# A change to a kernel

A Trainium2 kernel in raw Bass. Each change is traced through the code before it is run; then its result is given, and at the end why.

## The inputs

The reference program's inputs, by name, type and shape:

~~~text
x: float32 [4, 512, 128]
ctx_1024: float32 [4, 32, 128]
mask_Bx1xSxS2_ik1: int32 [4, 1, 512, 32]
g_xattn: float32 [4]
g_ffn: float32 [4]
L0_xattn_Wq: float32 [128, 128]
L0_xattn_bq: float32 [128]
L0_xattn_Wk: float32 [128, 128]
L0_xattn_bk: float32 [128]
L0_xattn_Wv: float32 [128, 128]
L0_xattn_bv: float32 [128]
L0_xattn_Wo: float32 [128, 128]
L0_xattn_bo: float32 [128]
L0_ffn_ln_scale: float32 [128]
L0_ffn_ln_bias: float32 [128]
L0_ffn_gate_w: float32 [8, 128]
L0_ffn_Wg: float32 [8, 128, 256]
L0_ffn_Wu: float32 [8, 128, 256]
L0_ffn_Wd: float32 [8, 256, 128]
L0_ffn_sWg: float32 [128, 256]
L0_ffn_sWu: float32 [128, 256]
L0_ffn_sWd: float32 [256, 128]
L1_xattn_ln1_g: float32 [128]
L1_xattn_ln1_b: float32 [128]
L1_xattn_ln2_g: float32 [128]
L1_xattn_ln2_b: float32 [128]
L1_xattn_Wq: float32 [128, 128]
L1_xattn_Wk: float32 [128, 128]
L1_xattn_Wv: float32 [128, 128]
L1_xattn_Wfc: float32 [128, 128]
L1_ffn_router_w: float32 [128, 8]
L1_ffn_w1: float32 [8, 128, 512]
L1_ffn_w2: float32 [8, 512, 128]
L1_ffn_bias: float32 [1, 1, 128]
L2_xattn_Wv: float32 [8, 8]
L2_xattn_Wk: float32 [8, 8]
L2_xattn_Wq: float32 [8, 8]
L2_xattn_Wout: float32 [128, 128]
L2_xattn_bout: float32 [128]
L2_ffn_router_w: float32 [8, 128]
L2_ffn_expert_bias: float32 [8]
L2_ffn_w1: float32 [8, 256, 128]
L2_ffn_w3: float32 [8, 256, 128]
L2_ffn_w2: float32 [8, 128, 256]
L2_ffn_sw1: float32 [2, 256, 128]
L2_ffn_sw3: float32 [2, 256, 128]
L2_ffn_sw2: float32 [2, 128, 256]
L3_xattn_Wq: float32 [128, 128]
L3_xattn_bq: float32 [128]
L3_xattn_Wv: float32 [128, 128]
L3_xattn_bv: float32 [128]
L3_ffn_Wr: float32 [128, 8]
L3_ffn_W1: float32 [8, 128, 512]
L3_ffn_b1: float32 [8, 512]
L3_ffn_W2: float32 [8, 512, 128]
L3_ffn_b2: float32 [8, 128]
~~~

## The kernel

This version passes the check below. Parts that the changes do not touch are left out, as marked.

~~~python
import concourse.bass as bass
from concourse import mybir
from contextlib import ExitStack
F32 = mybir.dt.float32
BF16 = mybir.dt.bfloat16
I32 = mybir.dt.int32
U32 = mybir.dt.uint32
ALU = mybir.AluOpType
ACT = mybir.ActivationFunctionType
AX = mybir.AxisListType
P = 128
B, S, D, KEYS = 4, 512, 128, 32
TOK = B * S
NTILE = TOK // P
NG = B
GT = S // P
HEADS, HD = 16, 8
HC = P // KEYS
NC = HEADS // HC
VW = HC * HD + HC
E = 8
EPS = 1e-5
LAYERS = 4
# ... lines 24 to 38 left out
def flamingo(nc, x_d, ctx_d, mask_d, cols_d, rows_d, attnw_d, small_d, w1_d, w2_d, b1_d, b2_d, out_d):
    ctx = ExitStack()
    with ctx:
# ... lines 42 to 46 left out
        ctx_sb = sb("ctx_sb", [P, D])
        ctxn = sb("ctxn", [P, D])
        ctxT = sb("ctxT", [P, P])
        ctxTn = sb("ctxTn", [P, P])
        ctxR = sb("ctxR", [P, 2, B, HC, KEYS])
        cols = sb("cols", [P, 10 + 4 * E])
        rows = sb("rows", [P, 5 * P + 8 + 8])
        attnw = sb("attnw", [P, 11, P])
        small = sb("small", [P, 3, HD])
        blockw = sb("blockw", [P, 3, P])
# ... lines 57 to 66 left out
        kblk = sb("kblk", [P, B, HEADS, KEYS])
        vblk = sb("vblk", [P, B, NC, VW])
        v3 = sb("v3", [KEYS, B, D])
# ... lines 70 to 72 left out
        prob = sb("prob", [P, 2, HEADS, KEYS])
        probT = sb("probT", [P, 2, NC, P])
# ... lines 75 to 78 left out
        stat = sb("stat", [P, 2 * GT, 6])
        mv = sb("mv", [P, 2 * GT, 2])
        rstd = sb("rstd", [P, 2 * GT])
# ... lines 82 to 85 left out
        router0 = sb("router0", [P, E])
        router0_b = sb("router0_b", [P, E])
        mx = sb("mx", [P, 2, HEADS])
        rinv = sb("rinv", [P, 2, HEADS])
        maskT = sb("maskT", [KEYS, TOK], BF16)
        every = sb("every", [KEYS, HEADS, KEYS], BF16)
        xfT = sb("xfT", [P, TOK])
        mask_i = xfT[0:KEYS, :].bitcast(I32)
# ... lines 94 to 101 left out
        place = sb("place", [P, GT, 2, E])
# ... lines 103 to 129 left out
        lgs = place[:, :, 0, :]
        ysb = xn2
        row = sb("row", [P, TURN], U32)
        ident = sb("ident", [P, P])
        headmask = sb("headmask", [P, HEADS])
        chunkmask = sb("chunkmask", [P, HC])
        before = sb("before", [P, P], BF16)
        onesb = sb("onesb", [P, P], BF16)
        ones = sb("ones", [1, P])
# ... lines 139 to 149 left out
        bank = [ctx.enter_context(nc.psum_tensor(f"bank{i}", [P, 512], F32)) for i in range(8)]
        slots = nc.dram_tensor("slots", [E * REGION, ROW], F32, kind="Internal").ap()
        slots1 = nc.dram_tensor("slots1", [SEG * CAP, ROW], F32, kind="Internal").ap()
        result = nc.dram_tensor("result", [2 * TOK, D], F32, kind="Internal").ap()
        C = {n: cols[:, i:i + 1] for i, n in enumerate(
            ["bq0", "bk0", "ln1_g", "ln1_b", "ln2_g", "ln2_b", "ffn_g", "ffn_b", "bq3", "bv3"])}
        router = [cols[:, 10 + E * l:10 + E * (l + 1)] for l in range(LAYERS)]
        R = {n: i * P for i, n in enumerate(["bv0", "bo0", "bo2", "bv3", "ffn1"])}
        ebias = rows[:, 5 * P:5 * P + E]
        gates = rows[:, 5 * P + E:5 * P + E + 8]
        WQ = [attnw[:, 0, :], attnw[:, 4, :], blockw[:, 0, :], attnw[:, 9, :]]
        WK = [attnw[:, 1, :], attnw[:, 5, :], blockw[:, 1, :], attnw[:, 10, :]]
        WV = [attnw[:, 2, :], attnw[:, 6, :], blockw[:, 2, :], attnw[:, 10, :]]
        WO = [attnw[:, 3, :], attnw[:, 7, :], attnw[:, 8, :], None]
        SCALE = [HD ** -0.5, HD ** -0.5, D ** -0.5, 1.0]
        ld_ctx = sem("ld_ctx")
        ld_x = sem("ld_x")
        ld_more_x = sem("ld_more_x")
        ld_small = sem("ld_small")
        ld_attn = sem("ld_attn")
        ld_mask = sem("ld_mask")
        ld_heads = sem("ld_heads")
# ... lines 172 to 174 left out
        blk_done = sem("blk_done")
        tg_done = sem("tg_done")
        names = [
            "c_stat", "c_root", "c_norm", "c_t", "c_T", "c_k", "c_kT", "c_v", "c_blk",
# ... lines 179 to 187 left out
        Z = {n: sem(n) for n in names}
# ... lines 189 to 201 left out
            return 16 * sum(len(range(q, TILES[i], n)) for i in range(l))
        def g_at(l, g):
            return l * NG + g
# ... lines 205 to 219 stand in the diff
        FIRST_PART = [20, 0, 24, 0]
        AHEAD = [4, 0, 2, 0]
        LATE_AT = [[], [], [-12] * 4 + [-11] * 3 + [-6] * 2 + [-5], []]
# ... lines 223 to 235 left out
        def last_step(l):
            return int(max(AT[l]["place"], AT[l]["scatter"] + 3) + 0.5) + PERIOD[l] * (NG - 1)
        def walk(l, tile, pieces, part=None):
            for s in range(int(min(AT[l].values())) - 1, last_step(l) + 1):
# ... lines 240 to 246 left out
                if part is not None and l and NSH[l - 1]:
                    for at, (g, i) in zip(LATE_AT[l - 1], late_parts(l - 1)):
                        if at == s:
# ... lines 250 to 265 left out
        def steps(tiles, step, engine=None):
# ... lines 267 to 270 left out
                step(s, e)
                e.pop(s - 2, None)
        block = ctx.enter_context(nc.Block())
# ... lines 274 to 283 stand in the diff
            sp.dma_start(attnw[:, 4:], attnw_d[:, 4:]).then_inc(ld_attn, 16)
            sp.dma_start(w1[0][:], w1_d[0]).then_inc(ld_w[0], 16)
            sp.dma_start(w2[0][:, 0:(E + 1) * 2], w2_d[0]).then_inc(ld_w[0], 16)
            sp.wait_ge(const, 1)
            sp.dma_start(slots1.rearrange("(t p) d -> p t d", p=P),
                         zeros[:].unsqueeze(1).to_broadcast([P, SEG * CAP // P, ROW])).then_inc(zero_done, 16)
            for h in range(HEADS):
                sp.dma_start(small[h * HD:(h + 1) * HD], small_d).then_inc(ld_heads, 16)
            for l in (1, 2):
                sp.dma_start(w1[l][:], w1_d[l]).then_inc(ld_w[l], 16)
                sp.dma_start(w2[l][:], w2_d[l]).then_inc(ld_w[l], 16)
            for l in range(LAYERS):
                src = slots1 if l == 1 else slots
                if l != 1:
                    npad = sum(1 for i in range(l + 1) if i != 1)
                    sp.wait_ge(Z["m_pad"], npad)
                    for r in numbers(mybir.EngineType.SP, pad_r, 0, E, E * REGION - P):
                        sp.dma_start(slots[bass.ds(r, P), :], zeros[:]).then_inc(padded, 16)
                    sp.wait_ge(padded, 16 * E * npad)
                else:
                    sp.wait_ge(zero_done, 16)
                sp.wait_ge(scat[l], 16 * TOPK[l] * NTILE)
                sp.wait_ge(Z["m_tab"], l + 1)
                base = tile_base(l)
                def load(s, r):
                    q = s % RING
                    if s >= RING:
                        sp.wait_ge(Z["t_x"], s + (base - RING + 1))
                        sp.wait_ge(Z["t_id"], s + (base - RING + 1))
                    sp.dma_start(xg[:, q, :], src[bass.ds(r, P), :]).then_inc(filled[q], 16)
# ... lines 314 to 318 left out
                for s in range(0, n, RING):
                    for i, r in enumerate(starts(s, min(RING, n - s))):
                        load(s + i, r)
                for q in range(RING):
                    sp.wait_ge(put[q], ring_base(l + 1, q))
                for g in range(NG):
                    for k in range(TOPK[l]):
                        r0 = k * TOK + g * S
                        sp.dma_start(pay[:, k, g * GT:(g + 1) * GT, 0:D],
                                     result[r0:r0 + S, :].rearrange("(t p) d -> p t d", p=P)).then_inc(back[g], 16)
                if l == 0:
                    sp.dma_start(w1[3][:, 0:E], w1_d[3]).then_inc(ld_w[3], 16)
                    sp.wait_ge(Z["s_y"], NG)
                    sp.dma_start(w2[3][:, 0:4 * E], w2_d[3]).then_inc(ld_w[3], 16)
                if l == 1:
                    sp.dma_start(b1[:], b1_d).then_inc(ld_w[3], 16)
                    sp.dma_start(b2, b2_d.to_broadcast([P, E * D])).then_inc(ld_w[3], 16)
            for g in range(NG):
                sp.wait_ge(Z["x_done"], g + 1)
                sp.dma_start(out_d[g * S:(g + 1) * S, :].rearrange("(t p) d -> p t d", p=P),
                             x[:, g * GT:(g + 1) * GT]).then_inc(out_done, 16)
            sp.wait_ge(out_done, 16 * NG)
        @block.gpsimd
        def _(pool):
            pool.memset(zeros[:], 0.0).then_inc(const, 1)
            pool.memset(ident[:], 0.0)
            pool.memset(headmask[:], 1.0)
# ... lines 346 to 348 left out
            pool.memset(ones[:], 1.0)
# ... lines 350 to 364 left out
            pool.affine_select(out=ident[:], in_=ident[:], compare_op=ALU.not_equal, fill=1.0, base=0,
# ... lines 366 to 370 left out
            pool.affine_select(out=every[:], in_=every[:], compare_op=ALU.not_equal, fill=1.0, base=0,
                               pattern=[[0, HEADS], [-1, KEYS]], channel_multiplier=1)
            pool.affine_select(out=headmask[:], in_=headmask[:], compare_op=ALU.is_ge, fill=0.0, base=0,
                               pattern=[[-HD, HEADS]], channel_multiplier=1)
            pool.affine_select(out=chunkmask[:], in_=chunkmask[:], compare_op=ALU.is_ge, fill=0.0, base=0,
                               pattern=[[-KEYS, HC]], channel_multiplier=1)
            pool.drain()
            pool.affine_select(out=headmask[:], in_=headmask[:], compare_op=ALU.is_ge, fill=0.0, base=HD - 1,
                               pattern=[[HD, HEADS]], channel_multiplier=-1)
            pool.affine_select(out=chunkmask[:], in_=chunkmask[:], compare_op=ALU.is_ge, fill=0.0, base=KEYS - 1,
                               pattern=[[KEYS, HC]], channel_multiplier=-1)
# ... lines 382 to 388 left out
            def roots(lo, hi, done, twice=False):
                pool.tensor_scalar(shift[:, lo:hi], mv[:, lo:hi, 0], -1.0, None, ALU.mult)
                if twice:
                    own(pool.tensor_scalar(rstd[:, lo:hi], mv[:, lo:hi, 1], 1 + EPS, EPS * EPS, ALU.mult, ALU.add))
                else:
                    own(pool.tensor_scalar(rstd[:, lo:hi], mv[:, lo:hi, 1], EPS, None, ALU.add))
                own(pool.tensor_tensor(rstd[:, lo:hi], rstd[:, lo:hi], minus_half[:, lo:hi], ALU.pow))
                pool.tensor_tensor(shift[:, lo:hi], shift[:, lo:hi], rstd[:, lo:hi],
# ... lines 397 to 402 left out
            def root_routed(l, g):
# ... lines 404 to 407 left out
                if l == 0:
                    if g:
                        pool.wait_ge(Z["r_pick"], g)
                    pool.tensor_scalar(spread0[:], mv[:, GT:, 1], EPS, None, ALU.add)
                    own(pool.tensor_scalar(rstd_twice[:], mv[:, GT:, 1], 1 + EPS, EPS * EPS, ALU.mult, ALU.add))
                    own(pool.tensor_tensor(rstd_twice[:], rstd_twice[:], minus_half[:, 0:GT], ALU.pow))
                    own(pool.tensor_tensor(again[:], spread0[:], rstd[:, GT:], ALU.mult))
                    pool.tensor_tensor(again[:], again[:], rstd_twice[:], ALU.mult).then_inc(Z["r_again"], 1)
            def scatter_rows(k, half):
                def scatter(l, g):
# ... lines 418 to 430 left out
                return scatter
            def context(l, g):
                pool.wait_ge(Z["c_stat"], 1)
                roots(GT, GT + 1, Z["c_root"])
            for l in range(LAYERS):
# ... lines 436 to 442 stand in the diff
                base = tile_base(l)
                for s in range(TILES[l]):
                    pool.wait_ge(Z["t_ysb"], s + (base + 1))
# ... lines 446 to 450 left out
                        bounds_check=2 * TOK - 1, oob_is_err=False).then_inc(put[s % RING], 16)
        @block.tensor
        def _(pe):
# ... lines 454 to 469 stand in the diff
                pe.matmul(out[:, 0:P], WK[l], src[:], start=True, stop=True).then_inc(Z["c_k"], 1)
# ... lines 471 to 489 stand in the diff
                    for i in range(WARM_UP):
# ... lines 491 to 496 stand in the diff
            def queries(l, g):
                pe.wait_ge(Z["a_xT"], g_at(l, g) + 1)
                if l == g == 0:
                    pe.wait_ge(ld_small, 16 * 3)
                pe.matmul(bank[0][:], WQ[l], xT[:], start=True, stop=True).then_inc(Z["a_q"], 1)
            def tile(l, s):
                if l == 3:
                    return
                if 0 <= s - 1 < NTILE:
                    n, N = s - 1, n_at(l, s - 1)
                    pe.wait_ge(Z["a_exp"], N + 1)
                    if N >= 1:
                        pe.wait_ge(Z["a_pT"], N)
                    pt = prob[:, n % 2].rearrange("p (c j) k -> p c (j k)", c=NC)
                    for c in range(NC):
                        last = pe.transpose(bank[4][:, c * P:(c + 1) * P], pt[:, c, :], ident[:])
                    last.then_inc(Z["a_pt"], 1)
                if 0 <= s - 3 < NTILE:
                    n, N = s - 3, n_at(l, s - 3)
                    pe.wait_ge(Z["a_oT"], N + 1)
                    if N >= 1:
                        pe.wait_ge(Z["a_x"], N)
                    if l != 1:
                        if n == 0:
                            pe.wait_ge(Z["bo_rows"], 1 + l // 2)
                        pe.matmul(bank[7][:, 0:P], onesb[:], bo_rows[:, l // 2, :], start=True, stop=False)
                    pe.matmul(bank[7][:, 0:P], oT[:, n % 2, :], WO[l], start=l == 1, stop=True).then_inc(Z["a_pr"], 1)
# ... lines 524 to 531 stand in the diff
                        pe.wait_ge(Z["s_x"], NG)
                    out = bank[2 + n % 2][:]
                    last = pe.matmul(out, qT[:, g % 2, n % GT * P:(n % GT + 1) * P],
# ... lines 535 to 539 left out
                if 0 <= s - 1 < NTILE:
                    n, N = s - 1, n_at(l, s - 1)
                    pe.wait_ge(Z["a_pT"], N + 1)
                    if N >= 1:
                        pe.wait_ge(Z["a_o"], N)
                    for c in range(NC):
# ... lines 546 to 548 left out
                if 0 <= s - 2 < NTILE:
                    n, N = s - 2, n_at(l, s - 2)
                    pe.wait_ge(Z["a_o"], N + 1)
                    if N >= 1:
                        pe.wait_ge(Z["a_oT"], N)
                    pe.transpose(bank[5][:, 0:P], o[:, n % 2, :], ident[:]).then_inc(Z["a_ot"], 1)
            def scores3(l, g):
# ... lines 556 to 561 stand in the diff
                                     kT[:, g * KEYS:(g + 1) * KEYS], start=True, stop=True)
                last.then_inc(Z["a_s"], 1)
            def transpose3(l, g):
                pe.wait_ge(Z["a_o"], n_at(3, g) + 1)
                pe.wait_ge(Z["a_pT"], n_at(3, g))
                for t in range(GT):
                    last = pe.transpose(bank[4][0:KEYS, t * P:(t + 1) * P], prob[:, 0, t, :], ident[:])
                last.then_inc(Z["a_pt"], 1)
            def values3(l, g):
                pe.wait_ge(Z["a_pT"], n_at(3, g) + 1)
                pe.wait_ge(Z["a_x"], n_at(3, g))
                for t in range(GT):
                    last = pe.matmul(bank[6][:, t * P:(t + 1) * P], probT[0:KEYS, 0, t, :], v3[:, g, :],
                                     start=True, stop=True)
                last.then_inc(Z["a_pr"], 1)
            def transpose_routed(l, g):
                pe.wait_ge(Z["r_sc"], g_at(l, g) + 1)
                if g_at(l, g) and (l < 3 or g == 0):
                    pe.wait_ge(Z["r_pos"], g_at(l, g))
                elif l == 3:
                    pe.wait_ge(Z["r_xT"], g_at(l, g))
                for t in range(GT):
                    last = pe.transpose(bank[1][:, t * P:(t + 1) * P], pay[:, 0, g * GT + t, 0:D], ident[:])
                last.then_inc(Z["r_xt"], 1)
            def logits(l, g):
# ... lines 587 to 589 left out
                src = xfT[:, g * S:(g + 1) * S]
                w = router[l] if l else router0[:]
                for t in range(GT):
                    last = pe.matmul(bank[BANK_R[l][1]][:, t * E:(t + 1) * E], src[:, t * P:(t + 1) * P], w,
                                     start=True, stop=True)
                last.then_inc(Z["r_lg"], 1)
            def ranks(l, g):
# ... lines 597 to 600 left out
                def add(out, w, counts, n, start=False, stop=False):
                    if l == 1:
                        return pe.matmul(out, w[:], counts.to_broadcast([P, n, 2, E]), start=start, stop=stop)
                    for k in range(TOPK[l]):
                        last = pe.matmul(out, w[:], counts[:, :, k:k + 1, :].to_broadcast([P, n, 2, E]),
                                         start=start and k == 0, stop=stop and k == TOPK[l] - 1)
                    return last
                pe.matmul(out, onesb[:], row_base[l == 1][:].unsqueeze(1).to_broadcast([P, GT, 2, E]), start=True, stop=False)
# ... lines 609 to 627 left out
            def shared(l, g, i):
                n = 2 * (NG * grown(NSH, l) + NSH[l] * g) + i
                if i < 2 * NSH[l]:
# ... lines 631 to 637 stand in the diff
                              start=True, stop=True)
                    pe.matmul(bank[4 + c][:], w1[l][:, E + j, (2 + c) * P:(3 + c) * P], xfT[:, g * S:(g + 1) * S],
                              start=True, stop=True).then_inc(Z["s_h"], 1)
# ... lines 641 to 654 left out
            def experts(l):
# ... lines 656 to 660 left out
                def transpose_x(k):
                    q = k % RING
                    pe.wait_ge(filled[q], 16 * (k // RING + 1) + ring_base(l, q))
                    pe.transpose(bank[k % 2][:, 0:P], xg[:, q, 0:D], ident[:]).then_inc(Z["t_x"], 1)
                def first(k, e):
# ... lines 666 to 670 left out
                    for c in range(WIDE // P):
                        last = pe.matmul(bank[2 + p][:, c * P:(c + 1) * P], weights[:, c * P:(c + 1) * P], xgT[:, p, :],
                                         start=True, stop=True)
# ... lines 674 to 681 stand in the diff
                        last = pe.matmul(bank[6 + k % 2][:, 0:D], hid[:, k % 2, c * P:(c + 1) * P],
                                         w2f[:, bass.ds(e * (nf * D) + c * D, D)], start=c == 0, stop=c == nf - 1)
                    last.then_inc(Z["t_y"], 1)
# ... lines 685 to 690 left out
                    if 0 <= k - 2 < n:
                        second(k - 2, e[k - 2])
                steps(n, step, (mybir.EngineType.PE, l))
# ... lines 694 to 702 stand in the diff
                    (at["tokens_r"], GROUPS, transpose_routed),
                    (at["logits"], GROUPS, logits),
                    (at["ranks"], GROUPS, ranks)], shared)
# ... lines 706 to 710 left out
        def _(act):
            act.wait_ge(const, 1)
            def preload(function):
# ... lines 714 to 742 stand in the diff
                                          scale=rstd[:, lo + t:lo + t + 1])
                last.then_inc(done, 1)
            def scale_tokens(l, g):
# ... lines 746 to 748 left out
                scale(lambda t: xn[:, t, :], lambda t: x[:, g * GT + t, :], 0, Z["a_sc"])
            def scale_routed(l, g):
                act.wait_ge(Z["r_root"], g_at(l, g) + 1)
                scale(lambda t: pay[:, 0, g * GT + t, 0:D], lambda t: x[:, g * GT + t, :], GT, Z["r_sc"])
            def copy_tokens(l, g):
# ... lines 754 to 756 left out
                if l == 1:
                    act.activation(xT[:], bank[0][:], ACT.Identity, bias=C["ln2_b"], scale=C["ln2_g"]).then_inc(Z["a_xT"], 1)
                else:
                    act.copy(xT[:], bank[0][:]).then_inc(Z["a_xT"], 1)
            def copy_queries(l, g):
                act.wait_ge(Z["a_q"], g_at(l, g) + 1)
                if l in (0, 3):
                    act.activation(qT[:, g % 2], bank[0][:], ACT.Identity,
                                   bias=C["bq0" if l == 0 else "bq3"]).then_inc(Z["a_qT"], 1)
                else:
                    act.copy(qT[:, g % 2], bank[0][:]).then_inc(Z["a_qT"], 1)
            def tile(l, s):
                if l == 3:
                    return
                if 0 <= s - 1 < NTILE:
                    n, N = s - 1, n_at(l, s - 1)
                    act.wait_ge(Z["a_pt"], N + 1)
                    if N >= 2:
                        act.wait_ge(Z["a_pv"], N - 1)
                    act.copy(probT[:, n % 2].rearrange("p c n -> p (c n)"), bank[4][:]).then_inc(Z["a_pT"], 1)
                if 0 <= s < NTILE:
                    act.wait_ge(Z["a_sub"], n_at(l, s) + 1)
                    act.activation(prob[:, s % 2], prob[:, s % 2], ACT.Exp, scale=SCALE[l]).then_inc(Z["a_exp"], 1)
                if 0 <= s - 2 < NTILE:
                    n, N = s - 2, n_at(l, s - 2)
                    act.wait_ge(Z["a_ot"], N + 1)
                    if N >= 2:
                        act.wait_ge(Z["a_pr"], N - 1)
                    act.copy(oT[:, n % 2, :], bank[5][:, 0:P]).then_inc(Z["a_oT"], 1)
            def exp3(l, g):
                act.wait_ge(Z["a_sub"], n_at(3, g) + 1)
                act.activation(prob[:, 0, 0:GT, :], prob[:, 0, 0:GT, :], ACT.Exp).then_inc(Z["a_exp"], 1)
            def copy3(l, g):
                act.wait_ge(Z["a_pt"], n_at(3, g) + 1)
                act.wait_ge(Z["a_pr"], n_at(3, g))
                act.copy(probT[0:KEYS, 0].rearrange("p t n -> p (t n)"), bank[4][0:KEYS, :]).then_inc(Z["a_pT"], 1)
            def copy_routed(l, g):
                act.wait_ge(Z["r_xt"], g_at(l, g) + 1)
                act.copy(xfT[:, g * S:(g + 1) * S], bank[1][:]).then_inc(Z["r_xT"], 1)
                if TOPK[l] == 2:
                    act.wait_ge(Z["r_sc"], g_at(l, g) + 1)
                    act.copy(pay[:, 1, g * GT:(g + 1) * GT, 0:D],
                             pay[:, 0, g * GT:(g + 1) * GT, 0:D]).then_inc(Z["r_rows"], 1)
            def exp_logits(l):
                act.wait_ge(Z["r_top"], l + 1)
                act.activation(ex[:], ex[:], ACT.Exp).then_inc(Z["r_ex"], 1)
            def shared(l, g, i):
# ... lines 804 to 809 left out
                elif l == 2 and (g, i) == late_parts(l)[-1]:
                    preload(ACT.Exp)
            def experts(l):
                base = tile_base(l)
                nf = FC[l]
                def copy_x(k):
                    act.wait_ge(Z["t_x"], k + (base + 1))
                    act.copy(xgT[:, k % 2, :], bank[k % 2][:, 0:P]).then_inc(Z["t_xT"], 1)
                def function(k, e):
# ... lines 819 to 828 left out
                    for c in range(nf):
                        last = act.activation(hid[:, p, c * P:(c + 1) * P], bank[2 + p][:, c * P:(c + 1) * P], ACT.Gelu,
                                              bias=b1[:, bass.ds(e * nf + c, 1)])
# ... lines 832 to 836 left out
                    if 0 <= k - 1 < n:
                        function(k - 1, e.get(k - 1))
                steps(n, step, (mybir.EngineType.Activation, l) if l == 3 else None)
# ... lines 840 to 848 stand in the diff
                    (0, three, exp3), (2, three, copy3),
                    (at["scale_r"], GROUPS, scale_routed),
                    (at["tokens_r"], GROUPS, copy_routed)], shared)
                exp_logits(l)
                if l in (1, 3):
                    preload(ACT.Gelu_apprx_tanh if l == 1 else ACT.Gelu)
# ... lines 855 to 859 left out
                if l < 2:
                    preload(ACT.Exp)
        @block.vector
        def _(dve):
            dve.wait_ge(const, 2)
            def statistics(g, lo, done):
                dve.drain()
                for t in range(GT):
                    dve.bn_stats(stat[:, lo + t, :], x[:, g * GT + t, :])
                dve.drain()
                for t in range(GT):
                    last = dve.bn_aggr(mv[:, lo + t, :], stat[:, lo + t, :])
                last.then_inc(done, 1)
            def stats(l, g):
                if g_at(l, g):
                    dve.wait_ge(Z["a_root"], g_at(l, g))
                if l == 0 and g < 2:
                    dve.wait_ge((ld_x, ld_more_x)[g], 16)
# ... lines 878 to 886 left out
            def prepare(l, g):
# ... lines 888 to 891 left out
            def bias_rows(i, name):
                dve.drain()
                dve.tensor_scalar(bo_left[:, 0], rows[:, R[name]:R[name] + P], 1.0 / KEYS, None, ALU.mult)
                dve.drain()
                for c in range(HC - 1):
                    dve.tensor_copy(bo_parts[:, c], bo_left[:, c])
                    dve.drain()
                    if c + 1 < HC - 1:
                        dve.tensor_tensor(bo_left[:, c + 1], bo_left[:, c], bo_parts[:, c], ALU.subtract)
                    if c == 0:
                        last = dve.tensor_scalar(bo_rows[:, i], bo_parts[:, 0], chunkmask[:, 0:1], None, ALU.mult)
                    else:
                        last = dve.scalar_tensor_tensor(bo_rows[:, i], bo_parts[:, c], chunkmask[:, c:c + 1], bo_rows[:, i],
                                                        ALU.mult, ALU.add)
# ... lines 906 to 933 stand in the diff
                        dve.tensor_copy(router0_b[:], bank[5][:, 3 * P:3 * P + E])
                    for b in range(B):
                        dve.tensor_tensor(kblk[:, b],
                                          kT[:, b * KEYS:(b + 1) * KEYS].unsqueeze(1).to_broadcast([P, HEADS, KEYS]),
                                          headmask[:].unsqueeze(2).to_broadcast([P, HEADS, KEYS]), ALU.mult)
                    dve.wait_ge(Z["c_v"], l + 1)
# ... lines 940 to 954 stand in the diff
                if 0 <= s - 4 < NTILE:
                    dve.wait_ge(Z["a_pr"], n_at(l, s - 4) + 1)
                    dve.scalar_tensor_tensor(x[:, s - 4, :], bank[7][:, 0:P], tg[:, l:l + 1], x[:, s - 4, :],
                                             ALU.mult, ALU.add).then_inc(Z["a_x"], 1)
                soft, norm = 0 <= s < NTILE, 0 <= s - 2 < NTILE
                if norm:
                    p, M = (s - 2) % 2, n_at(l, s - 2)
                    dve.wait_ge(Z["a_pv"], M + 1)
                    pv = bank[6][:, 0:NC * VW].rearrange("p (c w) -> p c w", c=NC)
                    dve.reciprocal(rinv[:, p, :].rearrange("p (c j) -> p c j", c=NC), pv[:, :, HC * HD:VW])
                if soft:
                    N = n_at(l, s)
                    dve.wait_ge(Z["a_s"], N + 1)
                    sc = bank[2 + s % 2][:].rearrange("p (h k) -> p h k", h=HEADS)
# ... lines 969 to 971 left out
                if norm:
                    if M >= 2:
                        dve.wait_ge(Z["a_ot"], M - 1)
                    dve.tensor_tensor(o[:, p, :].rearrange("p (c j d) -> p c j d", c=NC, j=HC),
                                      pv[:, :, 0:HC * HD].rearrange("p c (j d) -> p c j d", j=HC),
                                      rinv[:, p, :].rearrange("p (c j) -> p c j", c=NC).unsqueeze(3)
                                      .to_broadcast([P, NC, HC, HD]), ALU.mult).then_inc(Z["a_o"], 1)
                if soft:
                    if N >= 2:
                        dve.wait_ge(Z["a_pt"], N - 1)
                    dve.tensor_tensor(prob[:, s % 2], sc, mx[:, s % 2, :].unsqueeze(2).to_broadcast([P, HEADS, KEYS]),
                                      ALU.subtract).then_inc(Z["a_sub"], 1)
            def soft3(l, g):
                dve.wait_ge(Z["a_s"], n_at(3, g) + 1)
                dve.wait_ge(Z["a_pt"], n_at(3, g))
                sc = bank[2][:, 0:GT * KEYS].rearrange("p (t k) -> p t k", t=GT)
                dve.tensor_reduce(mx[:, 0, 0:GT], sc, AX.X, ALU.max)
                dve.drain()
                dve.tensor_tensor(prob[:, 0, 0:GT, :], sc, mx[:, 0, 0:GT].unsqueeze(2).to_broadcast([P, GT, KEYS]),
                                  ALU.subtract).then_inc(Z["a_sub"], 1)
            def norm3(l, g):
# ... lines 993 to 997 left out
                dve.tensor_tensor(prob[:, 0, 0:GT, :], prob[:, 0, 0:GT, :],
                                  rinv[:, 1, 0:GT].unsqueeze(2).to_broadcast([P, GT, KEYS]),
# ... lines 1000 to 1004 left out
            def pick(l, g):
# ... lines 1006 to 1011 left out
                if l == 2:
                    dve.tensor_tensor(lgs, lg, ebias.unsqueeze(1).to_broadcast([P, GT, E]), ALU.add)
# ... lines 1014 to 1022 left out
                dve.tensor_tensor(picks[:, g], iota_e[:].unsqueeze(1).unsqueeze(1).to_broadcast([P, GT, 2, E]),
                                  topi[:, :, 0:2].unsqueeze(3).to_broadcast([P, GT, 2, E]),
                                  ALU.is_equal).then_inc(Z["r_pick"], 1)
            def place_rows(l, g):
                dve.wait_ge(Z["r_rank"], g_at(l, g) + 1)
                rk = bank[BANK_R[l][2]][:, 0:GT * SEG].rearrange("p (t k e) -> p t k e", t=GT, k=2)
                if l == 1:
                    dve.tensor_tensor(place[:], rk, limit[:].unsqueeze(1).to_broadcast([P, GT, 2, E]), ALU.is_ge)
                    dve.drain()
                    dve.scalar_tensor_tensor(place[:], place[:], float(NOWHERE), rk, ALU.mult, ALU.add)
                    dve.drain()
                    rk = place[:]
                dve.tensor_tensor(place[:], rk, picks[:, g], ALU.mult)
                with nc.allow_low_precision(reason="counts up to 4, and whole numbers below 2 ** 24"):
# ... lines 1037 to 1039 left out
                    dve.tensor_reduce(pos[:, g * GT:(g + 1) * GT, :], place[:], AX.X, ALU.add).then_inc(Z["r_pos"], 1)
            def weights(l):
# ... lines 1042 to 1051 left out
                dve.tensor_tensor(wts[:], ex[:, :, 0:2], over[:].unsqueeze(2).to_broadcast([P, NTILE, 2]), ALU.mult)
                dve.drain()
                if l == 0:
# ... lines 1055 to 1060 left out
                    dve.tensor_tensor(wts[:], wts[:], over[:].unsqueeze(2).to_broadcast([P, NTILE, 2]), ALU.mult)
# ... lines 1062 to 1066 left out
            def tables(l):
                dve.tensor_tensor(ex[:], top[:], top[:, :, 0:1].to_broadcast([P, NTILE, 8]),
                                  ALU.subtract).then_inc(Z["r_top"], 1)
                if l == 1:
# ... lines 1071 to 1073 left out
                    dve.tensor_tensor(valid[:, 0:n].rearrange("p (e k j) -> p e k j", e=E, k=2),
                                      count[:].rearrange("p (k e) -> p e k", k=2).unsqueeze(3).to_broadcast([P, E, 2, CAP // P]),
# ... lines 1076 to 1086 left out
                dve.tensor_tensor(cmp1[:], cnt.unsqueeze(2).to_broadcast([P, E, NTILE]),
                                  slot128[:].unsqueeze(1).to_broadcast([P, E, NTILE]), ALU.is_gt)
# ... lines 1089 to 1092 left out
                dve.tensor_tensor(cmp2[:], upper[:], ntil[:].unsqueeze(1).to_broadcast([P, E, E]), ALU.mult)
# ... lines 1094 to 1096 left out
                dve.tensor_tensor(cumx[:], cum[:], ntil[:], ALU.subtract)
# ... lines 1098 to 1104 left out
                dve.tensor_tensor(ge_ex[:], ge_ex[:], ge_in[:], ALU.subtract)
                dve.tensor_scalar(te[:], te[:], float(E - 1), None, ALU.min)
                dve.drain()
                dve.tensor_tensor(tb[:], part[:], tb[:], ALU.subtract)
# ... lines 1109 to 1118 left out
                dve.tensor_scalar(diagonals[:, 0, 0:n], ident[:, 0:n], te[:], None, ALU.mult)
                dve.tensor_scalar(diagonals[:, 1, 0:n], ident[:, 0:n], start[:], None, ALU.mult)
                dve.tensor_scalar(diagonals[:, 2, 0:n], ident[:, 0:n], fill[:], float(P), ALU.mult,
# ... lines 1122 to 1183 left out
            def combine(l, g):
# ... lines 1185 to 1191 left out
                if l == 1:
                    xs = x[:, g * GT:(g + 1) * GT]
                    dve.tensor_tensor(xs, xs, brow[:].unsqueeze(1).to_broadcast([P, GT, D]), ALU.add)
                    dve.drain()
                if l == LAYERS - 1:
                    last.then_inc(Z["x_done"], 1)
            def combine_last(l, g):
                combine(l - 1, g)
# ... lines 1200 to 1212 stand in the diff
                if l == 3:
                    dve.wait_ge(ld_w[3], 16 * 4)
                tables(l)
                rest_of_parts(l, shared)
                experts(l)
            for g in range(NG):
                combine(LAYERS - 1, g)
def kernel(**inputs):
# ... lines 1221 to 1239 left out
    attnw = c(np.stack([a["L0_xattn_Wq"].T, a["L0_xattn_Wk"].T, a["L0_xattn_Wv"].T, a["L0_xattn_Wo"].T,
                        a["L1_xattn_Wq"], a["L1_xattn_Wk"], a["L1_xattn_Wv"], a["L1_xattn_Wfc"],
                        a["L2_xattn_Wout"].T, a["L3_xattn_Wq"], a["L3_xattn_Wv"]], axis=1))
    small = c(np.stack([a["L2_xattn_Wq"].T, a["L2_xattn_Wk"].T, a["L2_xattn_Wv"].T], axis=1))
    T = lambda w: w.transpose(0, 2, 1)
# ... lines 1245 to 1250 left out
    arrays = {"x": c(a["x"].reshape(TOK, D)), "ctx": c(a["ctx_1024"].reshape(B * KEYS, D)),
              "mask": c(a["mask_Bx1xSxS2_ik1"].reshape(TOK, KEYS).T), "cols": cols, "rows": rows, "attnw": attnw,
              "small": small, **{f"w1_{l}": w1[l] for l in range(LAYERS)}, **{f"w2_{l}": w2[l] for l in range(LAYERS)},
# ... lines 1254 to 1258 left out
    flamingo(nc, h["x"], h["ctx"], h["mask"], h["cols"], h["rows"], h["attnw"], h["small"],
             [h[f"w1_{l}"] for l in range(LAYERS)], [h[f"w2_{l}"] for l in range(LAYERS)], h["b1"], h["b2"], out)
    got = run_bass_kernel_spmd(nc, [{f"in_{n}": v for n, v in arrays.items()}], core_ids=[0])
    return got.results[0]["out_0"].reshape(B, S, D)
~~~

## The check

Each version is built for the chip and then run in the instruction-level simulator with its race detector on. The run must end, and the outputs must be finite and agree with the reference within bounds. A version can fail by a data race, a semaphore race, a deadlock, NaN or inf, wrong values, a read of memory that it has not written, or a refusal by the build. The simulator fills memory that was never written with NaN and refuses most reads of bytes that still belong to an earlier tile.

## Change 1, to the kernel above

~~~diff
--- before.py
+++ after.py
@@ -205,15 +205,17 @@
         def n_at(l, n):
             return l * NTILE + n
         PERIOD = [4, 4, 4, 3]
-        AT = [dict(combine=-8, stats=-8, scale=-7, tokens=-6, context=-5, queries=-3.5, stats_r=7, scale_r=7,
+        AT = [dict(combine=-8, stats=-8, scale=-5, tokens=-3, context_T=-8, context=-7, queries=-2,
+                   context_stat=1, context_root=2, context_norm=3, context_nT=5, stats_r=7, scale_r=7,
                    tokens_r=10, logits=10, pick=11, ranks=12, scatter=12,
-                   place=13, next_context=18),
+                   place=13),
               dict(combine=-9, stats=-7.5, scale=-7, tokens=-4, queries=-3, stats_r=7,
-                   scale_r=8, tokens_r=10, logits=10, pick=11, ranks=11, scatter=11, place=12, next_context=18),
+                   scale_r=8, tokens_r=10, logits=10, pick=11, ranks=11, scatter=11, place=12),
               dict(combine=-9, stats=-7, scale=-6, tokens=-5, queries=-4, stats_r=7, scale_r=8, tokens_r=9,
-                   logits=10, pick=11, ranks=12, scatter=12, place=13, next_context=20),
+                   logits=10, pick=11, ranks=12, scatter=12, place=13),
               dict(combine=-11.5, stats=-11.5, scale=-6, tokens=-5, queries=-5, stats_r=4, scale_r=5, tokens_r=7,
                    logits=8, pick=9, ranks=9, place=10, scatter=11)]
+        KEY_BANKS = [(5, 6), (4, 5), (4, 5), (0, 1)]
         BANK_R = [(1, 1, 1), (1, 1, 1), (1, 1, 1), (1, 3, 5)]
         GROUPS = range(NG)
         NSH = [1, 0, 2, 0]
@@ -274,10 +276,10 @@
         @block.sync
         def _(sp):
             x_rows = x_d.rearrange("(t p) d -> p t d", p=P)
+            sp.dma_start(x[:, 0:GT], x_rows[:, 0:GT]).then_inc(ld_x, 16)
             sp.dma_start(ctx_sb[:], ctx_d).then_inc(ld_ctx, 16)
-            sp.dma_start(x[:, 0:GT], x_rows[:, 0:GT]).then_inc(ld_x, 16)
+            sp.dma_start(attnw[:, 0:4], attnw_d[:, 0:4]).then_inc(ld_small, 16)
             sp.dma_start(cols[:], cols_d).then_inc(ld_small, 16)
-            sp.dma_start(attnw[:, 0:4], attnw_d[:, 0:4]).then_inc(ld_small, 16)
             sp.dma_start(rows[:], rows_d.to_broadcast([P, 5 * P + 16])).then_inc(ld_small, 16)
             sp.dma_start(x[:, GT:], x_rows[:, GT:]).then_inc(ld_more_x, 16)
             sp.dma_start(mask_i, mask_d).then_inc(ld_mask, 16)
@@ -436,7 +438,7 @@
                 at = AT[l]
                 walk(l, lambda l, s: None, [
                     (at["stats"], GROUPS, root),
-                    (at["context"] if l == 0 else 0, (0,) if l == 0 else (), context),
+                    *([(at["context_root"], (0,), context)] if l == 0 else []),
                     (at["stats_r"], GROUPS, root_routed),
                     *[(at["scatter"] + 2 * k + half, GROUPS, scatter_rows(k, half))
                       for k in range(TOPK[l]) for half in range(2)]])
@@ -454,16 +456,13 @@
             pe.wait_ge(const, 2)
             def context(l, g=0):
                 src = ctxTn if l == 1 else ctxT
-                out = bank[5]
+                out, values = bank[KEY_BANKS[l][0]], bank[KEY_BANKS[l][1]]
                 if l == 0:
-                    pe.wait_ge(ld_ctx, 16)
-                    pe.transpose(out[:, 0:P], ctx_sb[:], ident[:])
-                    pe.wait_ge(Z["c_norm"], 1)
-                    pe.transpose(out[:, P:2 * P], ctxn[:], ident[:]).then_inc(Z["c_t"], 1)
                     pe.wait_ge(Z["c_T"], 1)
                     pe.wait_ge(ld_small, 16 * 3)
                     pe.matmul(out[:, 3 * P:3 * P + E], C["ffn_b"].to_broadcast([P, P]), router[0], start=True, stop=True)
                 if l == 1:
+                    pe.wait_ge(Z["c_T"], 2)
                     pe.wait_ge(ld_attn, 16)
                 if l == 2:
                     pe.wait_ge(blk_done, 1)
@@ -471,19 +470,23 @@
                 if l < 3:
                     for b in range(B):
                         keys = ctxR[:, 1 if l == 1 else 0, b].rearrange("p j k -> p (j k)")
-                        last = pe.matmul(bank[6][:, b * P:(b + 1) * P], keys, WV[l], start=True, stop=l != 0)
+                        last = pe.matmul(values[:, b * P:(b + 1) * P], keys, WV[l], start=True, stop=l != 0)
                         if l == 0:
-                            last = pe.matmul(bank[6][:, b * P:(b + 1) * P], ones[:],
+                            last = pe.matmul(values[:, b * P:(b + 1) * P], ones[:],
                                              rows[0:1, R["bv0"]:R["bv0"] + P], start=False, stop=True)
                 else:
                     for b in range(B):
-                        pe.matmul(bank[6][0:KEYS, b * P:(b + 1) * P], src[:, b * KEYS:(b + 1) * KEYS], WV[l],
+                        pe.matmul(values[0:KEYS, b * P:(b + 1) * P], src[:, b * KEYS:(b + 1) * KEYS], WV[l],
                                   start=True, stop=False)
-                        last = pe.matmul(bank[6][0:KEYS, b * P:(b + 1) * P], ones[:, 0:KEYS],
+                        last = pe.matmul(values[0:KEYS, b * P:(b + 1) * P], ones[:, 0:KEYS],
                                          rows[0:1, R["bv3"]:R["bv3"] + P], start=False, stop=True)
                 last.then_inc(Z["c_v"], 1)
-            def next_context(l, g):
-                context(l + 1)
+            def context_T(l, g):
+                pe.wait_ge(ld_ctx, 16)
+                pe.transpose(bank[5][:, 0:P], ctx_sb[:], ident[:]).then_inc(Z["c_t"], 1)
+            def context_nT(l, g):
+                pe.wait_ge(Z["c_norm"], 1)
+                pe.transpose(bank[5][:, P:2 * P], ctxn[:], ident[:]).then_inc(Z["c_t"], 1)
             def transpose_tokens(l, g):
                 if l in (1, 2) and g == 0:
                     pe.wait_ge(back[0], 16 * sum(TOPK[:l]))
@@ -491,6 +494,8 @@
                         pe.matmul(bank[0][:].rearrange("p (t n) -> p t n", t=GT), onesb[:],
                                   onesb[:].unsqueeze(1).to_broadcast([P, GT, P]), start=True, stop=True)
                 pe.wait_ge(Z["a_sc"], g_at(l, g) + 1)
+                if l == 3 and g == 0:
+                    pe.wait_ge(Z["c_kT"], 4)
                 for t in range(GT):
                     last = pe.transpose(bank[0][:, t * P:(t + 1) * P], xn[:, t, :], ident[:])
                 last.then_inc(Z["a_xt"], 1)
@@ -524,8 +529,8 @@
                 if 0 <= s + 1 < NTILE:
                     n, N, g = s + 1, n_at(l, s + 1), (s + 1) // GT
                     pe.wait_ge(Z["a_qT"], g_at(l, g) + 1)
-                    if N == 0:
-                        pe.wait_ge(Z["c_blk"], 1)
+                    if n == 0:
+                        pe.wait_ge(Z["c_blk"], l + 1)
                     if N >= 2:
                         pe.wait_ge(Z["a_sub"], N - 1)
                     if n == 0 and l == 1:
@@ -556,6 +561,7 @@
                 pe.wait_ge(Z["a_qT"], g_at(l, g) + 1)
                 pe.wait_ge(Z["a_sub"], n_at(3, g))
                 if g == 0:
+                    pe.wait_ge(Z["c_blk"], 4)
                     pe.wait_ge(Z["s_x"], 2 * NG)
                 for t in range(GT):
                     last = pe.matmul(bank[2][:, t * KEYS:(t + 1) * KEYS], qT[:, g % 2, t * P:(t + 1) * P],
@@ -631,7 +637,6 @@
                     j, c = i // 2, i % 2
                     if g == 0 and i == 0:
                         pe.wait_ge(ld_w[l], 32)
-                        pe.wait_ge(Z["c_blk"], l + 2)
                     if n >= 2:
                         pe.wait_ge(Z["s_act"], n - 1)
                     pe.matmul(bank[2 + c][:], w1[l][:, E + j, c * P:(c + 1) * P], xfT[:, g * S:(g + 1) * S],
@@ -674,8 +679,6 @@
                     last.then_inc(Z["t_h"], 1)
                 def second(k, e):
                     pe.wait_ge(Z["t_hid"], k + (base + 1))
-                    if l == 1 and k == 0:
-                        pe.wait_ge(Z["c_blk"], l + 2)
                     if k >= 2:
                         pe.wait_ge(Z["t_ysb"], k + (base - 1))
                     for c in range(nf):
@@ -694,9 +697,11 @@
             for l in range(LAYERS):
                 three = GROUPS if l == 3 else ()
                 at = AT[l]
+                if l:
+                    context(l)
                 walk(l, tile, [
-                    (at["context"] if l == 0 else 0, (0,) if l == 0 else (), context),
-                    (at["next_context"] if l < 3 else 0, (0,) if l < 3 else (), next_context),
+                    *([(at["context_T"], (0,), context_T), (at["context"], (0,), context),
+                       (at["context_nT"], (0,), context_nT)] if l == 0 else []),
                     (at["tokens"], GROUPS, transpose_tokens),
                     (at["queries"], GROUPS, queries),
                     (0, three, scores3), (2, three, transpose3), (3, three, values3),
@@ -714,29 +719,31 @@
                 act.activation(unused[:], zeros[:, 0:1], function)
                 act.drain()
             def context(l, g=0):
-                src = bank[5]
+                src = bank[KEY_BANKS[l][0]]
                 if l == 0:
                     act.wait_ge(ld_small, 16 * 3)
                     act.activation(tg[:], gates, ACT.Tanh).then_inc(tg_done, 1)
-                    preload(ACT.Exp)
-                    act.wait_ge(Z["c_t"], 1)
-                    act.copy(ctxT[:], src[:, 0:P])
-                    act.activation(ctxTn[:], src[:, P:2 * P], ACT.Identity, bias=C["ln1_b"],
-                                       scale=C["ln1_g"])
-                    act.drain()
-                    for i, keys in enumerate((ctxT, ctxTn)):
-                        for b in range(B):
-                            last = act.copy(ctxR[:, i, b], keys[:, b * KEYS:(b + 1) * KEYS].unsqueeze(1)
-                                            .to_broadcast([P, HC, KEYS]))
-                    last.then_inc(Z["c_T"], 1)
                 act.wait_ge(Z["c_k"], l + 1)
                 if l in (0, 3):
                     act.activation(kT[:], src[:, 0:P], ACT.Identity,
                                    bias=C["bk0" if l == 0 else "bv3"]).then_inc(Z["c_kT"], 1)
                 else:
                     act.copy(kT[:], src[:, 0:P]).then_inc(Z["c_kT"], 1)
-            def next_context(l, g):
-                context(l + 1)
+            def repeat_keys(i, keys):
+                act.drain()
+                for b in range(B):
+                    last = act.copy(ctxR[:, i, b], keys[:, b * KEYS:(b + 1) * KEYS].unsqueeze(1)
+                                    .to_broadcast([P, HC, KEYS]))
+                last.then_inc(Z["c_T"], 1)
+            def context_T(l, g):
+                preload(ACT.Exp)
+                act.wait_ge(Z["c_t"], 1)
+                act.copy(ctxT[:], bank[5][:, 0:P])
+                repeat_keys(0, ctxT)
+            def context_nT(l, g):
+                act.wait_ge(Z["c_t"], 2)
+                act.activation(ctxTn[:], bank[5][:, P:2 * P], ACT.Identity, bias=C["ln1_b"], scale=C["ln1_g"])
+                repeat_keys(1, ctxTn)
             def scale(dst, src, lo, done):
                 for t in range(GT):
                     last = act.activation(dst(t), src(t), ACT.Identity, bias=shift[:, lo + t:lo + t + 1],
@@ -840,9 +847,11 @@
             for l in range(LAYERS):
                 three = GROUPS if l == 3 else ()
                 at = AT[l]
+                if l:
+                    context(l)
                 walk(l, tile, [
-                    (at["context"] if l == 0 else 0, (0,) if l == 0 else (), context),
-                    (at["next_context"] if l < 3 else 0, (0,) if l < 3 else (), next_context),
+                    *([(at["context_T"], (0,), context_T), (at["context"], (0,), context),
+                       (at["context_nT"], (0,), context_nT)] if l == 0 else []),
                     (at["scale"], GROUPS, scale_tokens),
                     (at["tokens"], GROUPS, copy_tokens),
                     (at["queries"], GROUPS, copy_queries),
@@ -906,28 +915,24 @@
                     if c + 1 < HC - 1:
                         dve.drain()
                 last.then_inc(Z["bo_rows"], 1)
+            def context_stat(l, g):
+                dve.wait_ge(ld_ctx, 16)
+                dve.bn_stats(stat[:, GT, :], ctx_sb[:])
+                dve.drain()
+                dve.bn_aggr(mv[:, GT, :], stat[:, GT, :]).then_inc(Z["c_stat"], 1)
+                dve.wait_ge(ld_small, 16 * 3)
+                dve.tensor_scalar(router0[:], router[0], C["ffn_g"], None, ALU.mult)
+                bias_rows(0, "bo0")
+            def context_norm(l, g):
+                dve.wait_ge(Z["c_root"], 1)
+                dve.tensor_scalar(ctxn[:], ctx_sb[:], mv[:, GT, 0:1], rstd[:, GT:GT + 1], ALU.subtract,
+                                  ALU.mult).then_inc(Z["c_norm"], 1)
+            def more_bias(l, g):
+                bias_rows(1, "bo2")
             def context(l, g=0):
                 if l == 0:
-                    dve.wait_ge(ld_ctx, 16)
-                    dve.bn_stats(stat[:, GT, :], ctx_sb[:])
-                    dve.drain()
-                    dve.bn_aggr(mv[:, GT, :], stat[:, GT, :]).then_inc(Z["c_stat"], 1)
-                    dve.wait_ge(Z["c_root"], 1)
-                    dve.tensor_scalar(ctxn[:], ctx_sb[:], mv[:, GT, 0:1], rstd[:, GT:GT + 1], ALU.subtract,
-                                      ALU.mult).then_inc(Z["c_norm"], 1)
                     dve.tensor_copy(vblk[:, :, :, HC * HD:VW].rearrange("p b c j -> p (b c) j"),
                                     chunkmask[:].unsqueeze(1).to_broadcast([P, B * NC, HC]))
-                    dve.wait_ge(ld_small, 16 * 3)
-                    dve.tensor_scalar(router0[:], router[0], C["ffn_g"], None, ALU.mult)
-                    bias_rows(0, "bo0")
-                    bias_rows(1, "bo2")
-                if l == 2:
-                    dve.wait_ge(ld_heads, 16 * HEADS)
-                    for i in range(3):
-                        last = dve.tensor_tensor(blockw[:, i, :].rearrange("p (h e) -> p h e", h=HEADS),
-                                                 small[:, i, :].unsqueeze(1).to_broadcast([P, HEADS, HD]),
-                                                 headmask[:].unsqueeze(2).to_broadcast([P, HEADS, HD]), ALU.mult)
-                    last.then_inc(blk_done, 1)
                 if l < 3:
                     dve.wait_ge(Z["c_kT"], l + 1)
                     if l == 0:
@@ -940,15 +945,20 @@
                     for b in range(B):
                         last = dve.tensor_tensor(
                             vblk[:, b, :, 0:HC * HD].rearrange("p c (j d) -> p c j d", j=HC),
-                            bank[6][:, b * P:(b + 1) * P].rearrange("p (c j d) -> p c j d", c=NC, j=HC),
+                            bank[KEY_BANKS[l][1]][:, b * P:(b + 1) * P].rearrange("p (c j d) -> p c j d", c=NC, j=HC),
                             chunkmask[:].unsqueeze(1).unsqueeze(3).to_broadcast([P, NC, HC, HD]), ALU.mult)
                     last.then_inc(Z["c_blk"], 1)
+                    if l == 1:
+                        dve.wait_ge(ld_heads, 16 * HEADS)
+                        for i in range(3):
+                            last = dve.tensor_tensor(blockw[:, i, :].rearrange("p (h e) -> p h e", h=HEADS),
+                                                     small[:, i, :].unsqueeze(1).to_broadcast([P, HEADS, HD]),
+                                                     headmask[:].unsqueeze(2).to_broadcast([P, HEADS, HD]), ALU.mult)
+                        last.then_inc(blk_done, 1)
                 else:
                     dve.wait_ge(Z["c_kT"], l + 1)
                     dve.wait_ge(Z["c_v"], l + 1)
-                    dve.tensor_copy(v3[:].rearrange("p b d -> p (b d)"), bank[6][0:KEYS, :]).then_inc(Z["c_blk"], 1)
-            def next_context(l, g):
-                context(l + 1)
+                    dve.tensor_copy(v3[:].rearrange("p b d -> p (b d)"), bank[KEY_BANKS[3][1]][0:KEYS, :]).then_inc(Z["c_blk"], 1)
             def tile(l, s):
                 if l == 3:
                     return
@@ -1200,13 +1210,14 @@
             for l in range(LAYERS):
                 three = GROUPS if l == 3 else ()
                 at = AT[l]
+                if l:
+                    context(l)
                 walk(l, tile, [
                     (0, three, soft3), (1, three, norm3), (4, three, into_x3),
                     (at["combine"], GROUPS if l else (), combine_last),
                     (at["stats"], GROUPS, stats),
-                    (at["context"] if l == 0 else 0, (0,) if l == 0 else (), context),
-                    (at["next_context"] if l < 3 else 0, (0,) if l < 3 else (), next_context),
-                    (1, (0,) if l == 0 else (), prepare),
+                    *([(at["context"], (0,), context), (at["context_stat"], (0,), context_stat),
+                       (at["context_norm"], (0,), context_norm), (4, (0,), prepare), (6, (0,), more_bias)] if l == 0 else []),
                     (at["stats_r"], GROUPS, stats_routed),
                     (at["pick"], GROUPS, pick),
                     (at["place"], GROUPS, place_rows)], shared)
~~~

### Trace

1. The diff, hunk by hunk.
   - `AT` drops `next_context`; layer 0 gains `context_T=-8`, `context=-7`, `context_stat=1`, `context_root=2`, `context_norm=3`, `context_nT=5`. Its scale, tokens and queries move to -5, -3 and -2. `KEY_BANKS` gives key and value banks per layer.
   - SP loads x before ctx, and attnw before cols.
   - Pool: `context` (rstd column GT) goes to step 2.
   - PE: the two ctx transposes become `context_T` (bank 5, columns 0:128) and `context_nT` (bank 5, columns 128:256), each incrementing `c_t`. Layer 1 waits `c_T` 2. Values go to `KEY_BANKS[l][1]`. Waits on `c_kT` 4 and `c_blk` l+1 or 4 are added; two `c_blk` waits go. `context(l)` runs before each later walk.
   - ACT: `repeat_keys`, `context_T` and `context_nT` split `c_T` into two increments.
   - DVE: `context_stat`, `context_norm` and `more_bias` are split out, `blockw` is built at l == 1, and `prepare` moves from 1 to 4.

2. SP order. `ld_small` still receives three loads and every reader waits `16 * 3`, the full count. `ld_x` and `ld_ctx` have one load each. The swap changes arrival time only.

3. Does the start stall? PE `context_T` waits `ld_ctx` and gives `c_t` 1. ACT `context_T` copies ctxT, drains, and `repeat_keys(0, ...)` gives `c_T` 1. PE `context` at -7 then runs and gives `c_k` and `c_v`. ACT gives `c_kT` 1, and DVE gives `c_blk` 1. Scores for n = 0 are in PE `tile(l, -1)` and wait `c_blk` 1. No step of this chain needs a later one.

4. The statistics chain. DVE at step 1 gives `c_stat`, Pool at 2 gives `c_root`, DVE at 3 gives `c_norm`, PE waits for it at 5. Pool's token roots stand at -8, -4, 0 and 4; DVE `stats` for g = 3 at step 4 waits `a_root` 3, given at Pool step 0. There is no cycle. `stat`/`mv` column GT is reused by the routed statistics from step 7, after `c_norm` in DVE's queue.

5. `bo_rows` 1 is wanted by PE `tile(0, 3)`, where n = 0. DVE supplies it in `context_stat` at step 1 through `bias_rows(0, "bo0")`. Count 2 comes from `more_bias` at 6 and layer 2 wants `1 + 2 // 2` = 2. Reuse of `bo_left` stays on DVE, behind the opening drain. The body of `prepare` is partly unprinted, so its move is not judged.

6. Layer 1 start: PE writes banks 4 and 5 in `context(1)`. Layer 0's last attention reads of them finished at `tile(18)`: `a_oT` for n = 15 is waited there, and `a_o` and `a_pT` for n = 15 earlier. The printed expert lines use banks `k % 2`, `2 + p` and `6 + k % 2`. Most of `shared`'s consumers are left out. New scores wait `c_blk` 2, which follows `c_kT` 2 and the DVE read of bank 5, so banks 4 and 5 are free before the tiles write them.

7. Layer 2 uses the same banks, with `blk_done` 1 raised in DVE `context(1)` before DVE can reach layer 2. Layer 3 uses banks 0 and 1: `transpose_tokens` waits `c_kT` 4 before overwriting bank 0, and `scores3` at step 0 waits `c_blk` 4, ahead of the routed transposes of bank 1 at 7. The removed `c_blk` waits protected banks that the moved contexts no longer take at those times.

8. `ctxR[:, 1]` and the added wait: `c_T` reaches 1 after index 0 and 2 after index 1, both from ACT in program order. Layer 1 waits 2 before reading. `src = ctxTn` is written before the same increment, with a drain inside `repeat_keys`.

9. Now `context_nT` at step 5 of layer 0, inside the attention pipeline. Who else uses bank 5 then? PE `tile` has `pe.transpose(bank[5][:, 0:P], o[:, n % 2, :], ident[:]).then_inc(Z["a_ot"], 1)` as its last instruction for `n = s - 2`, and ACT reads with `act.copy(oT[:, n % 2, :], bank[5][:, 0:P])` after `a_ot`.

10. Suppose the piece follows the tile within a step. PE `tile(0, 5)` waits `a_oT` 3 (n = 2) before bank 7. Later it transposes n = 3 into bank 5, having waited `a_oT` 3, and raises `a_ot` to 4. Next in the queue is `context_nT`: `pe.wait_ge(Z["c_norm"], 1)`, then `pe.transpose(bank[5][:, P:2 * P], ctxn[:], ident[:])`. Meanwhile ACT, released by `a_ot` 4, reads bank 5, columns 0:128.

11. Does `c_norm` order this? It is raised at DVE step 3. PE's `tile(5)` already waited `a_o` 4, raised in DVE `tile(5)`, after that in DVE order. So `c_norm` is satisfied and does not hold PE. ACT's `a_oT` 4 is not waited until PE `tile(6)`.

12. The walk's body is partly left out, so the other order is tried: with pieces before the tile, PE's previous instructions are `tile(4)`, ending with the bank-5 transpose of n = 2 and `a_ot` 3. ACT's copy of n = 2 then runs against `context_nT`, and `a_oT` 3 is waited only in `tile(5)`. The fault is the same. `tokens` for g = 2 is also at step 5 but stands after `context_nT` in the list.

13. The columns differ (0:128 against 128:256), but both lie in one 2 KiB bank and all four quadrants. The Trainium skill's PSUM page says that a TensorE write with a ScalarE access in one bank and quadrant collides even at disjoint columns, so ordering must be by bank. The bytes themselves do not overlap; only a bank check catches it.

14. The opposite side: ACT `context_nT` reads columns 128:256 while PE goes on to `tile(6)`. Its bank-5 transpose of n = 4 comes after the wait on `a_pT` 6, which ACT raises in `tile(6)`, behind `context_nT` and its drain in ACT's FIFO queue. That side is ordered. In the other placement `a_pT` 5, raised in ACT `tile(5)`, does the same.

15. Weighing. Deadlock, stale keys and the later layers' banks close on their printed waits. What remains is PE's normalised-context transpose into bank 5 with no wait on `a_oT`, while ACT is released to read that bank by the instruction just before. It holds under both placements in the walk, and the accesses come close together in time. The forecast is a PSUM bank conflict in layer 0 around step 5; the doubt is whether disjoint columns are reported.

Verdict before the run: it fails with a data race (chance of passing: 27 in 100).

### Result

The version failed with a data race.

~~~text
PsumBankConflict: PSUM bank conflict (core 0): Activation READ(bank5) and the earlier PE WRITE(bank5) both use PSUM bank 5, partitions 0-31, and nothing orders them: the earlier instruction is PE instruction #79 and engine Activation is only synchronized with PE instructions through #78.
Prior Instruction I-3009 :  PE Matmult wait:S[c_norm]>=1 out=[dt.float32@bank5_set+128:[[512, 128], [1, 128]]] in=[dt.float32@ident_set:[[128, 128], [1, 128]], dt.float32@ctxn_set:[[128, 128], [1, 128]]] start_tensor_calc=True stop_tensor_calc=True is_transpose=True tile_size=(128, 128) tile_position=(0, 0)  update:S[c_t]++1
Current Instruction I-8324 : ACT TensorCopy wait:S[a_pr]>=2 out=[dt.float32@oT_set+128:[[256, 128], [1, 128]]] in=[dt.float32@bank5_set:[[512, 128], [1, 128]]]  update:S[a_oT]++1
~~~

## Trying a fix

Step 10 found it. PE #79 is the `ctxn` transpose waiting `c_norm` 1; PE #78 is the n = 3 transpose. The ACT copy waiting `a_pr` 2 is N = 3, reading bank 5. `context_nT` must wait for that copy: `a_oT` 4.

~~~diff
--- before.py
+++ after.py
@@ -486,4 +486,5 @@
                 pe.transpose(bank[5][:, 0:P], ctx_sb[:], ident[:]).then_inc(Z["c_t"], 1)
             def context_nT(l, g):
+                pe.wait_ge(Z["a_oT"], 4)
                 pe.wait_ge(Z["c_norm"], 1)
                 pe.transpose(bank[5][:, P:2 * P], ctxn[:], ident[:]).then_inc(Z["c_t"], 1)
~~~

Four increments cover the bank-5 copies of n = 0 to 3, all that PE has released by then. ACT's fourth copy needs `a_ot` 4 and `a_pr` 2, both given by PE earlier, so the wait should close no cycle. ACT's later read of columns 128:256 is already ordered before PE's next bank-5 transpose. The remaining risk is a hidden second fault, in the moved `prepare` or in layer 1's banks 4 and 5 beside left-out shared-expert consumers. Chance of passing: 80 in 100.

The patched version passed the check.

The pass confirms that `a_oT` 4 orders the bank-5 write and closes no cycle; nothing was run on a chip. The patch cures the fault and keeps the change's schedule. It gives up the overlap with ACT's fourth copy: PE would otherwise meet that count in `tile(0, 6)`, after the bank-4 transposes. Another place is there, after its own `a_oT` wait before bank 7 and before its wait on `a_pT` 6. That place was not run.

## Why change 1 failed

PSUM has to be ordered by bank and 32-partition quadrant, not by column. In the passing kernel both context transposes ran in `context` at -5, before any tile used bank 5, and PE then waited `c_T`, behind ACT's reads.

The fault is one that a chip can meet too: the Trainium skill's PSUM page reports `PSUM_COLLISION` and wrong read data for a TensorE write overlapping a ScalarE read in one bank and quadrant, even at disjoint columns.

The trace in hindsight. Steps 10 and 11 decided it, and step 13 supplied the bank rule. The result settles two doubts: the tile comes before the piece within a step, so step 12's other placement is not the real one, and disjoint columns of one bank are reported. Step 4's reuse of column GT, step 5's `prepare`, and the banks of steps 6 and 7 rested partly on left-out lines, and the failing run stopped in layer 0 before reaching the later layers. The patched version leaves all of them unchanged and passed, so the check found no second fault there.

To carry over. When a PSUM write moves from a prologue into a running pipeline, list every other engine that reads or writes that bank around the new position, and check that waits, direct or through other instructions, order those accesses by bank and quadrant, not by column.
